# A change to a kernel

A Trainium2 kernel in raw Bass. Each change is traced through the code before it is run; then its result is given, and at the end why.

## The inputs

From the reference program:

~~~python
kernel_name = 'mk_flamingo_gated_d1_seqx_r2_7afba2'
~~~

The reference program's inputs, by name, type and shape:

~~~text
x: float32 [8, 512, 1024]
ctx_2048: float32 [8, 512, 1024]
mask_Bx1x2048_fk1: float32 [8, 1, 1024]
g_xattn: float32 [1]
g_ffn: float32 [1]
L0_xattn_Wq: float32 [512, 512]
L0_xattn_bq: float32 [512]
L0_xattn_Wk: float32 [512, 512]
L0_xattn_bk: float32 [512]
L0_xattn_Wv: float32 [512, 512]
L0_xattn_bv: float32 [512]
L0_ffn_input2: float32 [1024, 1024]
L0_ffn_scale: float32 []
L0_ffn_scale1: float32 []
~~~

## The kernel

This version passes the check below. Parts that the changes do not touch are left out, as marked.

~~~python
from contextlib import ExitStack
import concourse.bass as bass
from concourse import mybir
ALU = mybir.AluOpType
ACT = mybir.ActivationFunctionType
AX = mybir.AxisListType.X
F32 = mybir.dt.float32
F32R = mybir.dt.float32r
BF16 = mybir.dt.bfloat16
U32 = mybir.dt.uint32
P = 128
HALF = 512
EPS = 1e-5
NEG_Q, NEG_K = 8000.0, 125.0
EXPONENT_BITS = 0x7F800000
F8_MIN_NORMAL = 2.0 ** -6
ROUND_TO_4_BITS = 1.5 * 2.0 ** 20
F8_OVERFLOW = 2.0 ** 120 / 1.8
def counted(value):
    return not isinstance(value, int) or value > 0
def flamingo_gated_layer(nc, x, ctx, mask, g_xattn, g_ffn, Wq, bq, Wk, bk, Wv, bv, W2, scale, scale1, out):
    B, C, T = x.shape
    S = ctx.shape[2]
    HEADS, D = 16, C // 16
    CB = C // P
    QH = P // D
    QUADS = C // P
    NQ = B * QUADS
    SJ = S // P
    TH = T // HALF
    TC = HALF // P
    KC = T // P
    INV_SQRT_D = 1.0 / float(D) ** 0.5
# ... lines 34 to 36 left out
    q_scr = nc.dram_tensor("q_scr", [2, B * C, T], F32, kind="Internal").ap()
    k_scr = nc.dram_tensor("k_scr", [2, B * C, S], F32, kind="Internal").ap()
    v_scr = nc.dram_tensor("v_scr", [NQ, S, P], F32, kind="Internal").ap()
    inv_scr = nc.dram_tensor("inv_scr", [TH, QH, HALF], F32, kind="Internal").ap()
    qx_scr = nc.dram_tensor("qx_scr", [2, B, T], F32, kind="Internal").ap()
    kx_scr = nc.dram_tensor("kx_scr", [4, B, S], F32, kind="Internal").ap()
    ctxs = ExitStack()
    with ctxs:
        def sem(name, stack=ctxs):
            return stack.enter_context(nc.semaphore(name))
        def sb(name, shape, dt, stack=ctxs):
            return stack.enter_context(nc.sbuf_tensor(name, shape, dt))
        def pb(name, shape, dt, stack=ctxs):
            return stack.enter_context(nc.psum_tensor(name, shape, dt))
# ... lines 51 to 59 left out
        def f8_step(step, y, big, q, isnan):
            if step == 0:
                return nc.vector.tensor_scalar(big.bitcast(U32), y.bitcast(U32), EXPONENT_BITS, None, ALU.bitwise_and)
            if step == 1:
                return nc.vector.tensor_scalar(big, big, F8_MIN_NORMAL, ROUND_TO_4_BITS, ALU.max, ALU.mult)
            if step == 2:
                return nc.vector.tensor_tensor(y, y, big, ALU.add)
            if step == 3:
                return nc.vector.tensor_tensor(q, y, big, ALU.subtract)
            if step == 4:
                return nc.vector.tensor_scalar(isnan, q, F8_OVERFLOW, 0.0, ALU.mult, ALU.mult)
            return nc.vector.tensor_tensor(q, q, isnan, ALU.add)
        STG = 4
# ... lines 73 to 154 left out
        den_done = sem("den_done")
        o_copied = sem("o_copied")
        den_copied = sem("den_copied")
        den_moved = sem("den_moved")
        inv_done = sem("inv_done")
        inv_moved = sem("inv_moved")
        inv_spread = sem("inv_spread")
        tm_loaded = sem("tm_loaded")
        res_loaded = [sem(f"res_loaded{i}") for i in range(2)]
        norm_done = sem("norm_done")
        rs2_done = sem("rs2_done")
        y8_turned = sem("y8_turned")
        ffn_done = sem("ffn_done")
        ffn_added = sem("ffn_added")
        out_stored = sem("out_stored")
        last_done = sem("last_done")
# ... lines 171 to 198 left out
        with ExitStack() as at:
            NSLOT = 2 * SJ * QH
            KX, KS = 98, 100
            PR = 4
            XLEAD = 19
# ... lines 204 to 210 left out
            o_raw = sb("o_raw", [P, TH, HALF], F32, at)
            den = sb("den", [P, HALF], F32, at)
            inv_b = sb("inv_b", [P, TH, HALF], F32, at)
# ... lines 214 to 222 left out
            NB, NB_LAST = len(bank), 5
            GK = CB * 2
            GV = SJ
            G = 2 * GK + GV
            G_MAX = 12
            def slots_of_group(g):
                first = XLEAD + 4 * (g - G_MAX)
                return range(first, min(first + 4, NSLOT)) if g >= G_MAX else range(0)
            def bank_of_group(g, more):
                return bank[g % NB] if more else bank[g % NB_LAST]
            def first(b):
                return isinstance(b, int) and b == 0
            def w_bank(n, cb):
                return bank[(4, 4, 0)[n] + cb]
            def run_batches(eng, batch):
                batch(0, True)
                if B > 2:
                    with eng.Fori(1, B - 1) as b:
                        batch(b, True)
                batch(B - 1, False)
            STACK_DMAS = 4
            NORM_STEPS = 15
            def real(n):
                return not isinstance(n, int) or 0 <= n < NQ
            def loads_of_parity(m, p):
                return 8 * (m - p) + 16
            def maxima_at(n, k):
                return (n + 1, 1, k - XLEAD) if k >= XLEAD else (n, 0, k + NSLOT - XLEAD)
            def s_bank_of(n, k):
                return s_bank[(NSLOT * n + k) % NB3]
            F_JOBS = {23: "max1", 31: "ffn0", 47: "ffn1", 55: "max0"}
            DEN_AT = {35: 0, 39: 1, 43: 2}
            DEN_AFTER = {3: 3, 7: 4, 11: 5}
            NG = 6
            SUM_OF_GROUP = (2, 1, 3, 6, 5, 7)
            GROUP_OF_SUM = {1: 1, 2: 0, 3: 2, 5: 4, 6: 3, 7: 5}
            MERGED = (0, 4)
            JOBS = []
            for k in range(NSLOT):
# ... lines 262 to 264 left out
            JOB_AT = {job: at_ for at_, job in enumerate(JOBS)}
            def x_bank_of(n, kind, k):
                return x_bank[(len(JOBS) * n + JOB_AT[kind, k]) % NB3]
            def quad_of_job(n, kind, k):
                if kind == "tile":
                    return maxima_at(n, k)[0]
                return {"ffn0": n - 2, "ffn1": n - 2, "max1": n, "max0": n + 1}[kind]
# ... lines 272 to 285 left out
                    if was in ("ffn0", "ffn1"):
                        return ffn_added, 2 * m + (was == "ffn1") + 1
                    return max_copied, 2 * m + (was == "max1") + 1
            def tile_of_max(i):
                return i // 32, i % 32 // 8, i % 8 // 2, i % 2
            LAST = NQ - 1
            FFN_AT = (31, 47)
            def ordinary(m):
                return real(m) and m != LAST
            def run_periods(period):
                for n in range(NQ + 2):
                    period(n, n % 2)
            with nc.Block() as block:
                @block.gpsimd
                def _(pool):
                    def invert_std(b):
                        pool.wait_ge(ve_done, b + 1)
                        nc.gpsimd.tensor_tensor(rstd[:, :], ve[:, :], neg_half[:, :], ALU.pow).then_inc(rstd_done, 1)
                    def batch(b, more):
                        for e in range(2 * GK):
                            if e == GK and more:
                                invert_std(b + 1)
                            pool.wait_ge(qk_hi, b * 2 * GK + e + 1)
                            if counted(32 * (b * (2 * GK // STG) + e // STG)):
                                pool.wait_ge(qk_stored[e % STG], 32 * (b * (2 * GK // STG) + e // STG))
                            g = e if e < GK else e + GV
                            nc.gpsimd.tensor_tensor(stage_lo[:, e % STG], stage[:, g % STG], stage_hi[:, e % STG].bitcast(F32),
                                                    ALU.subtract).then_inc(qk_lo, 1)
                    def wait_stage_free():
                        for i in range(STG):
                            pool.wait_ge(v_stored[i], 16 * B * (GV // STG))
                            pool.wait_ge(qk_stored[i], 32 * B * (2 * GK // STG))
                    def wait_sum_free(n, r):
                        m, was = (n, r - 4) if r >= 4 else (n - 1, r + 4)
                        if m < 0:
                            return
                        if was in MERGED:
                            pool.wait_ge(merged[was // 4], 16 * (m + 1))
                        else:
                            pool.wait_ge(den_done, NG * m + GROUP_OF_SUM[was] + 1)
                    def add_pair(n, r):
                        a = 2 * r % PR
                        wait_sum_free(n, r)
                        for h in range(QH):
                            pool.wait_ge(exp_done, NSLOT * n + 2 * QH * r + QH + h + 1)
                            nc.gpsimd.tensor_tensor(sums[r % 4][:, h], probs[:, a, h], probs[:, a + 1, h],
                                                    ALU.add).then_inc(pair_done, 1)
                    def merge(n, th):
                        pool.wait_ge(pair_done, QH * (SJ * n + 4 * th + 2))
                        pool.dma_start(sums[1], sums[0], accum_op=ALU.add).then_inc(merged[th], 16)
                    def weigh(m):
                        if counted(NORM_STEPS * m):
                            pool.wait_ge(norm_done, NORM_STEPS * m)
                        pool.wait_ge(o_copied, 2 * (m + 1))
                        pool.wait_ge(inv_spread, 16 * 2 * (m + 1))
                        nc.gpsimd.tensor_tensor(y[:, :], o_raw[:, :, :].rearrange("p a t -> p (a t)"),
                                                inv_b[:, :, :].rearrange("p a t -> p (a t)"), ALU.mult).then_inc(norm_done, 1)
                    def add_residual(m, p):
                        pool.wait_ge(norm_done, NORM_STEPS * m + 1)
                        pool.wait_ge(res_loaded[p], loads_of_parity(m, p))
                        nc.gpsimd.tensor_tensor(res[p][:, :], res[p][:, :], y[:, :], ALU.add).then_inc(norm_done, 1)
                    def period(n, p):
                        for r in range(SJ):
                            if n == 0 and r == 0:
                                wait_stage_free()
                            if real(n) and (n, r) != (LAST, SJ - 1):
                                add_pair(n, r)
                            if real(n) and r % 4 == 1:
                                merge(n, r // 4)
                            if r == 3 and ordinary(n - 1):
                                weigh(n - 1)
                                add_residual(n - 1, 1 - p)
                            if r == 4 and real(n - 1):
                                if n - 1 == LAST:
                                    pool.wait_ge(last_done, 10)
                                else:
                                    pool.wait_ge(norm_done, NORM_STEPS * (n - 1) + 6)
                                nc.gpsimd.tensor_tensor(rs2[:, :], ve2[:, :], neg_half[:, 0:1], ALU.pow).then_inc(rs2_done, 1)
                    pool.memset(ident_f[:, :], 0.0).then_inc(ident_done, 1)
                    pool.wait_ge(ident_done, 1)
                    pool.affine_select(out=ident_f[:, :], in_=ident_f[:, :], compare_op=ALU.not_equal, fill=1.0,
                                       base=0, pattern=[[-1, P]], channel_multiplier=1).then_inc(ident_done, 1)
                    pool.memset(ones[:, :], 1.0).then_inc(ident_done, 1)
                    pool.memset(neg_half[:, :], -0.5).then_inc(ident_done, 1)
                    nc.gpsimd.memset(neg_max[:, :].bitcast(F32), 0.0).then_inc(init_done, 1)
                    pool.wait_ge(ident_done, 4)
                    invert_std(0)
                    run_batches(pool, batch)
                    run_periods(period)
                @block.sync
                def _(sp):
                    def load_mask(b):
                        sp.dma_start(m_b[:, :], mask[b, 0, :].partition_broadcast(P)).then_inc(m_loaded, 16)
# ... lines 379 to 413 left out
                    def wait_stored(b):
                        for i in range(STG):
                            sp.wait_ge(v_stored[i], 16 * (b + 1) * (GV // STG))
                            sp.wait_ge(qk_stored[i], 32 * (b + 1) * (2 * GK // STG))
                    def stack_k(m, p):
# ... lines 419 to 425 left out
                        for at_, part in ((0, 0), (D, 1), (2 * D, 0)):
                            sp.dma_start(k_st[p][at_:at_ + D, :, :].bitcast(F32), k_part[part]).then_inc(k_stacked, 16)
                        sp.dma_start(k_st[p][96:KS, :, :].bitcast(F32), kx_scr[:, bass.ds(m // QUADS, 1), :].broadcast_to((4, QH, S))).then_inc(k_stacked, 16)
                    def stack_q(m, th, p):
                        if m > 0 and m % QUADS == 0 and th == 0:
                            wait_stored(m // QUADS)
                        if m >= 2:
                            sp.wait_ge(scores_ready, NSLOT * (m - 2) + 32 * (th + 1))
                            sp.wait_ge(x_ready, NSLOT * (m - 1))
                        q_part = [q_scr[part, bass.ds(m * P, P), :].rearrange("(h d) (a t) -> d a h t", d=D, a=TH) for part in range(2)]
                        for at_, part in ((0, 0), (D, 0), (2 * D, 1)):
                            sp.dma_start(q_st[p][at_:at_ + D, th, :, :].bitcast(F32), q_part[part][:, th]).then_inc(q_stacked[th], 16)
                        row = qx_scr[:, bass.ds(m // QUADS, 1), th * HALF:(th + 1) * HALF]
                        sp.dma_start(q_st[p][96:98, th, :, :].bitcast(F32), row.broadcast_to((2, QH, HALF))).then_inc(q_stacked[th], 16)
                    def load_v(m, p):
                        if counted(2 * SJ * (m - 1)):
                            sp.wait_ge(pv_done, 2 * SJ * (m - 1))
                        sp.dma_start(v_t[p][:, :, :], v_scr[bass.ds(m, 1), :, :].rearrange("o (j s) d -> s (o j) d", s=P)).then_inc(v_loaded[p], 16)
                    def move_den(m, th):
                        sp.wait_ge(den_copied, 2 * m + th + 1)
                        sp.dma_start(den_c[:, :], den[0:P:D, :]).then_inc(den_moved, 16)
                    def move_inv(m, th):
                        sp.wait_ge(inv_done, 2 * (2 * m + th + 1))
                        sp.dma_start(inv_scr[th].rearrange("h (u v) -> (h u) v", u=D), inv_c[:, :]).then_inc(inv_moved, 16)
                    def spread_inv(m, th):
                        sp.wait_ge(inv_moved, 16 * (2 * m + th + 1))
                        if counted(NORM_STEPS * (m - 1) + 1):
                            sp.wait_ge(norm_done, NORM_STEPS * (m - 1) + 1)
                        sp.dma_start(inv_b[:, th, :], inv_scr[th].unsqueeze(1).broadcast_to((QH, D, HALF))).then_inc(inv_spread, 16)
                    def load_tm(m):
                        if counted(16 * 2 * m):
                            sp.wait_ge(inv_spread, 16 * 2 * m)
                        for th in range(TH):
                            row = mask[m // QUADS, :, th * HALF:(th + 1) * HALF]
                            sp.dma_start(tm_c[:, th, :], row.broadcast_to((QH, HALF))).then_inc(tm_loaded, 16)
                    def turn_y8(m):
                        sp.wait_ge(norm_done, NORM_STEPS * (m + 1))
                        if counted(m):
                            sp.wait_ge(ffn_done, 2 * m)
                        sp.dma_start_transpose(y8_t[:, :, :], y8[:, :]).then_inc(y8_turned, 16)
                    def set_max(m, th, p):
                        sp.wait_ge(max_copied, 2 * m + th + 1)
                        sp.dma_start(q_st[p][KX:KS, th, :, :].bitcast(F32), max_rows[:, :].bitcast(F32)).then_inc(max_set, 16)
                    def turn_last():
                        for h in range(2):
                            sp.wait_ge(last_done, 10 + F8_STEPS * (h + 1))
                            if h == 0:
                                sp.wait_ge(ffn_done, 2 * LAST)
                            sp.dma_start_transpose(y8_t[:, 4 * h:4 * h + 4, :], y8[:, h * HALF:(h + 1) * HALF]).then_inc(last_turned[h], 16)
                    def store_last(p):
                        for h in range(2):
                            s = slice(h * HALF, (h + 1) * HALF)
                            sp.wait_ge(ffn_added, 2 * LAST + h + 1)
                            sp.dma_start(out_rows[bass.ds(LAST * P, P), s], res[p][:, s]).then_inc(half_stored[h], 16)
                    def load_res(m, p):
                        if counted(16 * (m - 1)):
                            sp.wait_ge(out_stored, 16 * (m - 1))
                        sp.dma_start(res[p][:, :], x_rows[bass.ds(m * P, P), :]).then_inc(res_loaded[p], 16)
                    def store(m, p):
                        sp.wait_ge(ffn_added, 2 * (m + 1))
                        sp.dma_start(out_rows[bass.ds(m * P, P), :], res[p][:, :]).then_inc(out_stored, 16)
                    def period(n, p):
                        if n > 0 and real(n + 1):
                            stack_k(n + 1, 1 - p)
                            stack_q(n + 1, 1, 1 - p)
                        if ordinary(n - 1):
                            move_den(n - 1, 1)
                            load_res(n - 1, 1 - p)
                        if ordinary(n - 2):
                            turn_y8(n - 2)
                        if ordinary(n - 1):
                            move_inv(n - 1, 1)
                        if real(n):
                            set_max(n, 1, p)
                        if ordinary(n - 1):
                            spread_inv(n - 1, 1)
                        if real(n):
                            load_tm(n)
                        if real(n + 1):
                            load_v(n + 1, 1 - p)
                        if real(n) and real(n + 2):
                            stack_q(n + 2, 0, p)
                        if real(n):
                            move_den(n, 0)
                        if ordinary(n - 2):
                            store(n - 2, p)
                        if real(n):
                            move_inv(n, 0)
                        if real(n + 1):
                            set_max(n + 1, 0, 1 - p)
                        if real(n):
                            spread_inv(n, 0)
                        if n == LAST:
                            load_res(n, p)
                        if n - 2 == LAST:
                            turn_last()
                            store_last(p)
                    sp.dma_start(m_rows[:, :], mask.rearrange("b o t -> (b o) t")).then_inc(mask_loaded, 16)
# ... lines 524 to 536 left out
                    for r in range(1, 4):
                        sp.dma_start(kx_scr[r].rearrange("b (u v) -> b u v", v=64),
                                     kc[:, min(r, 2) - 1, :].bitcast(F32).unsqueeze(1).broadcast_to((B, S // 64, 64))).then_inc(stored, 16)
                    run_batches(sp, batch)
                    run_periods(period)
                    sp.wait_ge(out_stored, 16 * LAST)
                    for i in range(2):
                        sp.wait_ge(half_stored[i], 16)
                @block.scalar
                def _(act):
                    def load_ctx(b):
                        act.wait_ge(clo_done, b * CB)
                        for cb in range(CB):
                            act.dma_start(c_raw[:, cb], ctx[b, cb * P:(cb + 1) * P, :]).then_inc(c_loaded[cb], 16)
                    def load_x(b):
                        act.wait_ge(xlo_done, b * CB)
                        for cb in range(CB):
                            act.dma_start(x_raw[:, cb], x[b, cb * P:(cb + 1) * P, :]).then_inc(x_loaded[cb], 16)
                    def load_w2(b):
                        if counted(b):
                            act.wait_ge(w2_done, b)
                        act.dma_start(w2f[:, :, :], W2[bass.ds(b * (W2B * P), W2B * P), :].rearrange("(a p) n -> p a n", p=P)).then_inc(w2_loaded, 16)
                    def split_ctx(b):
                        if counted(b * G - GK):
                            act.wait_ge(group_done, b * G - GK)
                        for cb in range(CB):
                            act.wait_ge(c_loaded[cb], 16 * (b + 1))
                            nc.scalar.activation(c_hi[:, cb], c_raw[:, cb], ACT.Copy).then_inc(chi_done, 1)
                    def high(b, g):
                        e = g if g < GK else g - GV
                        act.wait_ge(evacuated, b * G + g + 1)
                        if counted(32 * (b * (2 * GK // STG) + e // STG)):
                            act.wait_ge(qk_stored[e % STG], 32 * (b * (2 * GK // STG) + e // STG))
                        nc.scalar.activation(stage_hi[:, e % STG], stage[:, g % STG], ACT.Copy).then_inc(qk_hi, 1)
                    def high_w(n):
                        for cb in range(CB):
                            act.wait_ge(w_turned, n * CB + cb + 1)
                            nc.scalar.activation(w_hi[w_names[n]][:, cb], w_bank(n, cb)[:, :], ACT.Copy).then_inc(hi_done, 1)
                    def begin():
                        high_w(1)
                        for g in range(GK // 2):
                            high(0, g)
                        high_w(2)
                        act.wait_ge(gates_loaded, 64)
                        nc.scalar.activation(gt[:, 0:2], gl[:, 0:2], ACT.Tanh).then_inc(tanh_done, 1)
                        act.wait_ge(stored, 16 * 5)
                        load_w2(0)
# ... lines 584 to 608 left out
                    def exp(n, k):
                        c, h = k // QH, k % QH
                        if h == 0:
                            if counted(2 * SJ * n + c - PR + 1):
                                act.wait_ge(pv_done, 2 * SJ * n + c - PR + 1)
                            if counted(SJ * n + c // 2 - PR // 2 + 1):
                                act.wait_ge(pair_done, QH * SJ * n + QH * (c // 2 - PR // 2 + 1))
                        act.wait_ge(scores_ready, NSLOT * n + k + 1)
                        nc.scalar.activation(probs[:, c % PR, h, :], s_bank_of(n, k)[:, :], ACT.Exp).then_inc(exp_done, 1)
                    def copy_o(m, th):
                        act.wait_ge(pv_done, 2 * SJ * m + SJ * (th + 1))
                        if counted(NORM_STEPS * (m - 1) + 1):
                            act.wait_ge(norm_done, NORM_STEPS * (m - 1) + 1)
                        nc.scalar.activation(o_raw[:, th], o_bank[:, :], ACT.Copy).then_inc(o_copied, 1)
                    def copy_den(m, th):
                        act.wait_ge(den_done, NG * m + 3 * (th + 1))
                        if counted(16 * (2 * m + th)):
                            act.wait_ge(den_moved, 16 * (2 * m + th))
                        nc.scalar.activation(den[:, :], d_bank[:, :], ACT.Copy).then_inc(den_copied, 1)
                    def copy_max(n, m, th, k):
                        act.wait_ge(max_turned, 2 * m + th + 1)
                        if counted(16 * (2 * m + th)):
                            act.wait_ge(max_set, 16 * (2 * m + th))
                        nc.scalar.activation(max_rows[:, :], x_bank_of(n, f"max{th}", k)[0:2 * QH * TC, 0:P],
                                             ACT.Copy).then_inc(max_copied, 1)
                    def scale_rstd(m):
                        act.wait_ge(rs2_done, m + 1)
                        nc.scalar.activation(rss[:, :], scl[:, :], ACT.Copy, scale=rs2[:, 0:1]).then_inc(norm_done, 1)
                        act.wait_ge(norm_done, NORM_STEPS * m + 7)
                        nc.scalar.activation(nb2[:, :], mv2[:, 0:1], ACT.Copy, scale=rss[:, 1:2]).then_inc(norm_done, 1)
                    def normalize_last(m, p):
                        act.wait_ge(rs2_done, m + 1)
                        nc.scalar.activation(rss[:, :], scl[:, :], ACT.Copy, scale=rs2[:, 0:1]).then_inc(last_normed, 1)
                        act.wait_ge(last_normed, 1)
                        nc.scalar.activation(nb2[:, :], mv2[:, 0:1], ACT.Copy, scale=rss[:, 1:2]).then_inc(last_normed, 1)
                        act.wait_ge(last_normed, 2)
                        for h in range(2):
                            s = slice(h * HALF, (h + 1) * HALF)
                            nc.scalar.activation(y[:, s], res[p][:, s], ACT.Identity, bias=nb2[:, 0:1],
                                                 scale=rss[:, 0:1]).then_inc(last_normed, 1)
                    def normalize(m, p):
                        act.wait_ge(norm_done, NORM_STEPS * m + 8)
                        nc.scalar.activation(y[:, :], res[p][:, :], ACT.Identity, bias=nb2[:, 0:1],
                                             scale=rss[:, 0:1]).then_inc(norm_done, 1)
                    def period(n, p):
                        for k in range(NSLOT):
                            if real(n):
                                exp(n, k)
                            if k == 3 and ordinary(n - 1):
                                copy_o(n - 1, 1)
                            if k == 12 and ordinary(n - 1):
                                copy_den(n - 1, 1)
                            if k == 23 and real(n):
                                copy_max(n, n, 1, 23)
                            if k == 35 and real(n):
                                copy_o(n, 0)
                            if k == 44 and real(n):
                                copy_den(n, 0)
                            if k == 50 and ordinary(n - 1):
                                scale_rstd(n - 1)
                            if k == 51 and ordinary(n - 1):
                                normalize(n - 1, 1 - p)
                            if k == 55 and real(n + 1):
                                copy_max(n, n + 1, 0, 55)
                        if n - 1 == LAST:
                            normalize_last(LAST, 1 - p)
# ... lines 675 to 740 left out
                    def scores(n, p, k):
                        th, j, h = k // 32, k % 32 // QH, k % QH
                        if j == 0 and h == 0:
                            pe.wait_ge(max_set, 16 * (2 * n + th + 1))
                        if counted(NSLOT * n + k - NB3 + 1):
                            pe.wait_ge(exp_done, NSLOT * n + k - NB3 + 1)
                        else:
                            pe.wait_ge(evacuated, (B - 1) * G + 4 * NB_LAST + k + 1)
                        nc.tensor.matmul(s_bank_of(n, k)[:, :], k_st[p][0:KS, h, j * P:(j + 1) * P],
                                         q_st[p][0:KS, th, h, :], start=True, stop=True).then_inc(scores_ready, 1)
                    def wait_bank(n, kind, k):
                        free, count = freed(n, kind, k)
                        if free is not None and counted(count):
                            pe.wait_ge(free, count)
# ... lines 755 to 794 left out
                    def denominators_last():
                        pe.wait_ge(exp_done, NSLOT * (LAST + 1))
                        for c in (2 * SJ - 2, 2 * SJ - 1):
                            for h in range(QH):
                                last = nc.tensor.matmul(d_bank[D * h:D * (h + 1), :], ones[:, :], probs[:, c % PR, h, :],
                                                        start=False, stop=(c == 2 * SJ - 1))
                        last.then_inc(den_done, 1)
# ... lines 802 to 813 left out
                    def turn_max(n, k, m, th):
                        pe.wait_ge(negmax_done, 3 * (2 * m + th + 1))
                        wait_bank(n, f"max{th}", k)
                        nc.tensor.matmul(x_bank_of(n, f"max{th}", k)[:, 0:P], neg_max[:, :], ident_r[:, :], start=True,
                                         stop=True).then_inc(max_turned, 1)
                    def ffn(n, k, m, half):
                        pe.wait_ge(y8_turned, 16 * (m + 1))
                        wait_bank(n, f"ffn{half}", k)
                        for kc in range(KC):
                            last = nc.tensor.matmul(x_bank_of(n, f"ffn{half}", k)[:, :], y8_t[:, kc, :],
                                                    w2q[:, kc, half * HALF:(half + 1) * HALF],
                                                    start=(kc == 0), stop=(kc == KC - 1))
                        last.then_inc(ffn_done, 1)
                    def slot(n, p, k):
                        m, odd, i = maxima_at(n, k)
                        if real(n):
                            scores(n, p, k)
                        if real(m):
                            scores_for_max(n, k, m, (p + odd) % 2, i)
                        if k % 4 == 3:
                            if k >= 7 and real(n):
                                times_v(n, p, (k - 7) // 4)
                            if k < 7 and real(n - 1):
                                times_v(n - 1, 1 - p, 15)
                        if k in DEN_AT and real(n):
                            denominators(n, DEN_AT[k])
                        if k in DEN_AFTER and real(n - 1):
                            if (n - 1, DEN_AFTER[k]) == (LAST, NG - 1):
                                denominators_last()
                            else:
                                denominators(n - 1, DEN_AFTER[k])
                        if k == 23 and real(n):
                            turn_max(n, k, n, 1)
                        if k == 55 and real(n + 1):
                            turn_max(n, k, n + 1, 0)
                        if k in FFN_AT and ordinary(n - 2):
                            ffn(n, k, n - 2, FFN_AT.index(k))
                    def period(n, p):
                        for k in range(NSLOT):
                            slot(n, p, k)
                        if n - 2 == LAST:
                            ffn_last(n)
# ... lines 856 to 863 left out
                def _(dve):
                    def low_ctx(b):
                        for cb in range(CB):
                            dve.wait_ge(chi_done, b * CB + cb + 1)
                            nc.vector.tensor_tensor(c_lo[:, cb], c_raw[:, cb], c_hi[:, cb].bitcast(F32),
                                                    ALU.subtract).then_inc(clo_done, 1)
# ... lines 870 to 909 left out
                    def normalize(b):
                        dve.wait_ge(rstd_done, b + 1)
                        for cb in range(CB):
                            nc.vector.tensor_scalar(xn[:, cb], x_raw[:, cb], mv[:, cb, 0:1], rstd[:, cb:cb + 1],
                                                    ALU.subtract, ALU.mult).then_inc(xn_done, 1)
                    n_chain = [0]
                    def chain(ins):
                        n_chain[0] += 1
                        ins.then_inc(chain_done, 1)
                        dve.wait_ge(chain_done, n_chain[0])
                    def low_w(n):
                        for cb in range(CB):
                            dve.wait_ge(hi_done, n * CB + cb + 1)
                            nc.vector.tensor_tensor(w_lo[w_names[n]][:, cb], w_bank(n, cb)[:, :],
                                                    w_hi[w_names[n]][:, cb].bitcast(F32), ALU.subtract).then_inc(lo_done, 1)
                    def setup():
# ... lines 926 to 928 left out
                        nc.vector.tensor_scalar(kx[:, :], m_rows[:, :], 1.0, -NEG_K, ALU.subtract, ALU.mult).then_inc(extra_done, 1)
                        nc.vector.tensor_scalar(kc[:, 0, :], m_rows[:, 0:64], 0.0, NEG_K, ALU.mult, ALU.add).then_inc(extra_done, 1)
                        nc.vector.tensor_scalar(kc[:, 1, :], m_rows[:, 0:64], 0.0, 1.0, ALU.mult, ALU.add).then_inc(extra_done, 1)
                        dve.wait_ge(m_turned, 1)
                        nc.vector.tensor_copy(sm_cols[:, :], bank[3][:, 0:B * SJ]).then_inc(m_copied, 1)
                        dve.wait_ge(m_copied, 1)
                    def gates():
                        dve.wait_ge(tanh_done, 1)
                        chain(nc.vector.tensor_copy(g1[:, :], gt[:, 0:1]))
                        chain(nc.vector.tensor_copy(scl[:, 0:1], gl[:, 2:3]))
                        chain(nc.vector.tensor_scalar(scl[:, 1:2], gl[:, 2:3], -1.0, None, ALU.mult))
                        chain(nc.vector.tensor_copy(scl1[:, :], gl[:, 3:4]))
                        chain(nc.vector.reciprocal(gt[:, 2:4], gl[:, 2:4]))
                        chain(nc.vector.tensor_tensor(gt[:, 2:3], gt[:, 2:3], gt[:, 3:4], ALU.mult))
                        chain(nc.vector.tensor_tensor(g2[:, :], gt[:, 1:2], gt[:, 2:3], ALU.mult))
# ... lines 944 to 954 left out
                    def batch(b, more):
                        dve.wait_ge(m_loaded, 16 * (b + 1))
                        if counted(b * G):
                            dve.wait_ge(evacuated, b * G)
                        nc.vector.tensor_scalar(m_bs[:, :], m_b[:, :], INV_SQRT_D, None, ALU.mult).then_inc(mbs_done, 1)
                        if first(b):
                            begin()
# ... lines 962 to 987 left out
                    def max_and_evacuate(b, g):
                        slots = slots_of_group(g)
                        for k in slots[:CB - 1]:
                            slot(-1, 1, k)
                        evacuate(b, g, False)
                        for k in slots[CB - 1:]:
                            slot(-1, 1, k)
                    def maximum(n, m, i, k):
                        th, h, tc, sh = tile_of_max(i)
                        if i % 32 == 0:
                            if counted(3 * (2 * m + th - 1)):
                                dve.wait_ge(negmax_done, 3 * (2 * m + th - 1))
                        dve.wait_ge(x_ready, NSLOT * m + i + 1)
                        at = h * TC + tc
                        nc.vector.tensor_reduce(part_max[:, th, sh, at:at + 1], x_bank_of(n, "tile", k)[:, :], AX,
                                                ALU.max).then_inc(max_done, 2)
                    def negate_max(m, th):
                        done = 3 * (2 * m + th)
                        dve.wait_ge(max_done, 2 * NSLOT * m + 2 * 32 * (th + 1))
                        dve.wait_ge(init_done, 1)
                        if counted(done):
                            dve.wait_ge(negmax_done, done)
                        nc.vector.tensor_tensor(row_max[:, :], part_max[:, th, 0], part_max[:, th, 1], ALU.max).then_inc(negmax_done, 1)
                        dve.wait_ge(negmax_done, done + 1)
                        if counted(2 * m + th):
                            dve.wait_ge(max_turned, 2 * m + th)
                        R = QH * TC
                        nc.vector.tensor_scalar(neg_max[:, 0:R], row_max[:, :], -1.0, None, ALU.mult).then_inc(negmax_done, 1)
                        dve.wait_ge(negmax_done, done + 2)
                        nc.vector.scalar_tensor_tensor(neg_max[:, R:2 * R], row_max[:, :], -1.0, neg_max[:, 0:R].bitcast(F32),
                                                       ALU.mult, ALU.subtract).then_inc(negmax_done, 1)
                    def invert(m, th):
                        done = 2 * (2 * m + th)
                        dve.wait_ge(den_moved, 16 * (2 * m + th + 1))
                        if counted(16 * (2 * m + th)):
                            dve.wait_ge(inv_moved, 16 * (2 * m + th))
                        nc.vector.reciprocal(inv_c[:, :], den_c[:, :]).then_inc(inv_done, 1)
                        dve.wait_ge(inv_done, done + 1)
                        dve.wait_ge(tm_loaded, 16 * TH * (m + 1))
                        nc.vector.scalar_tensor_tensor(inv_c[:, :], inv_c[:, :], g1[:, 0:1], tm_c[:, th], ALU.mult,
                                                       ALU.mult).then_inc(inv_done, 1)
                    def norm(m, p, step):
                        x1 = res[p]
                        dve.wait_ge(norm_done, NORM_STEPS * m + step)
                        if step in (2, 3):
                            ins = nc.vector.bn_stats(st2[:, step - 2], x1[:, (step - 2) * HALF:(step - 1) * HALF])
                        elif step == 4:
                            ins = nc.vector.bn_aggr(mv2[:, :], st2[:, :, :])
                        elif step == 5:
                            if counted(m):
                                dve.wait_ge(rs2_done, m)
                            ins = nc.vector.tensor_scalar(ve2[:, :], mv2[:, 1:2], EPS, None, ALU.add)
                        else:
                            if step == 12:
                                dve.wait_ge(y8_turned, 16 * m)
                            ins = f8_step(step - 9, y[:, :], big[:, :], y8[:, :], isnan[:, :])
                        ins.then_inc(norm_done, 1)
                    def add_ffn(n, m, p, half, k):
                        s = slice(half * HALF, (half + 1) * HALF)
                        dve.wait_ge(ffn_done, 2 * m + half + 1)
                        nc.vector.scalar_tensor_tensor(res[p][:, s], x_bank_of(n, f"ffn{half}", k)[:, :], g2[:, 0:1],
                                                       res[p][:, s], ALU.mult, ALU.add).then_inc(ffn_added, 1)
                    def finish_last(m, p):
                        x1 = res[p]
                        a, b = slice(0, HALF), slice(HALF, T)
                        dve.wait_ge(norm_done, NORM_STEPS * m)
                        dve.wait_ge(o_copied, 2 * m + 1)
                        dve.wait_ge(inv_spread, 16 * (2 * m + 1))
                        nc.vector.tensor_tensor(y[:, a], o_raw[:, 0], inv_b[:, 0], ALU.mult).then_inc(last_done, 1)
                        dve.wait_ge(last_done, 1)
                        dve.wait_ge(res_loaded[p], loads_of_parity(m, p))
                        nc.vector.tensor_tensor(x1[:, a], x1[:, a], y[:, a], ALU.add).then_inc(last_done, 1)
                        dve.wait_ge(last_done, 2)
                        nc.vector.bn_stats(st2[:, 0], x1[:, a]).then_inc(last_done, 1)
                        dve.wait_ge(pv_done, 2 * SJ * (m + 1))
                        nc.vector.scalar_tensor_tensor(y[:, b], o_bank[:, :], g1[:, 0:1], m_b[:, b], ALU.mult,
                                                       ALU.mult).then_inc(last_done, 1)
                        dve.wait_ge(den_done, NG * (m + 1))
                        nc.vector.reciprocal(inv_b[:, 1], d_bank[:, :]).then_inc(last_done, 1)
                        dve.wait_ge(last_done, 5)
                        nc.vector.tensor_tensor(y[:, b], y[:, b], inv_b[:, 1], ALU.mult).then_inc(last_done, 1)
                        dve.wait_ge(last_done, 6)
                        nc.vector.tensor_tensor(x1[:, b], x1[:, b], y[:, b], ALU.add).then_inc(last_done, 1)
                        dve.wait_ge(last_done, 7)
                        nc.vector.bn_stats(st2[:, 1], x1[:, b]).then_inc(last_done, 1)
                        dve.wait_ge(last_done, 8)
                        nc.vector.bn_aggr(mv2[:, :], st2[:, :, :]).then_inc(last_done, 1)
                        dve.wait_ge(last_done, 9)
                        dve.wait_ge(rs2_done, m)
                        nc.vector.tensor_scalar(ve2[:, :], mv2[:, 1:2], EPS, None, ALU.add).then_inc(last_done, 1)
                    def round_last(m):
                        for h in range(2):
                            s = slice(h * HALF, (h + 1) * HALF)
                            dve.wait_ge(last_normed, 3 + h)
                            for step in range(F8_STEPS):
                                dve.wait_ge(last_done, 10 + F8_STEPS * h + step)
                                if step == 3:
                                    dve.wait_ge(y8_turned, 16 * m)
                                f8_step(step, y[:, s], big[:, s], y8[:, s], isnan[:, s]).then_inc(last_done, 1)
                    NORM_AT = {43: (2, 3), 44: (4,), 45: (5,), 59: (9, 10)}
                    NORM_AT_2 = {3: (11,), 11: (12,), 19: (13, 14)}
                    def slot(n, p, k):
                        m, odd, i = maxima_at(n, k)
                        if real(m):
                            maximum(n, m, i, k)
                        if k == 19 and real(n):
                            negate_max(n, 1)
                        if k == 51 and real(n + 1):
                            negate_max(n + 1, 0)
                        if k in FFN_AT and real(n - 2):
                            add_ffn(n, n - 2, p, FFN_AT.index(k), k)
                        if k == 23 and ordinary(n - 1):
                            invert(n - 1, 1)
                        if k == 55 and real(n):
                            invert(n, 0)
                        if ordinary(n - 1):
                            for step in NORM_AT.get(k, ()):
                                norm(n - 1, 1 - p, step)
                        if ordinary(n - 2):
                            for step in NORM_AT_2.get(k, ()):
                                norm(n - 2, p, step)
                    def period(n, p):
                        for k in range(NSLOT):
                            if n - 1 == LAST and k == 23:
                                finish_last(LAST, 1 - p)
                            slot(n, p, k)
                        if n - 1 == LAST:
                            round_last(LAST)
                    setup()
                    low_ctx(0)
# ... lines 1118 to 1120 left out
_INS = ['x', 'ctx_2048', 'mask_Bx1x2048_fk1', 'g_xattn', 'g_ffn', 'L0_xattn_Wq', 'L0_xattn_bq', 'L0_xattn_Wk',
        'L0_xattn_bk', 'L0_xattn_Wv', 'L0_xattn_bv', 'L0_ffn_input2', 'L0_ffn_scale', 'L0_ffn_scale1']
def kernel(**inputs):
# ... lines 1124 to 1129 left out
    for name in _INS:
        a = _np.ascontiguousarray(inputs[name])
        arrays[f"in_{name}_dram"] = a
        args.append(nc.dram_tensor(f"in_{name}_dram", a.shape, _mybir.dt.from_np(a.dtype), kind="ExternalInput").ap())
    shape = arrays["in_x_dram"].shape
    args.append(nc.dram_tensor("out_0_dram", shape, _mybir.dt.float32, kind="ExternalOutput").ap())
# ... lines 1136 to 1139 left out
~~~

## The check

Each version is built for the chip and then run in the instruction-level simulator with its race detector on. The run must end, and the outputs must be finite and agree with the reference within bounds. A version can fail by a data race, a semaphore race, a deadlock, NaN or inf, wrong values, a read of memory that it has not written, or a refusal by the build. The simulator fills memory that was never written with NaN and refuses most reads of bytes that still belong to an earlier tile.

## Change 1, to the kernel above

~~~diff
--- before.py
+++ after.py
@@ -158,9 +158,10 @@
         den_moved = sem("den_moved")
         inv_done = sem("inv_done")
         inv_moved = sem("inv_moved")
-        inv_spread = sem("inv_spread")
+        inv_spread = [sem(f"inv_spread{i}") for i in range(TH)]
         tm_loaded = sem("tm_loaded")
         res_loaded = [sem(f"res_loaded{i}") for i in range(2)]
+        half_weighed = sem("half_weighed")
         norm_done = sem("norm_done")
         rs2_done = sem("rs2_done")
         y8_turned = sem("y8_turned")
@@ -250,9 +251,9 @@
                 return (n + 1, 1, k - XLEAD) if k >= XLEAD else (n, 0, k + NSLOT - XLEAD)
             def s_bank_of(n, k):
                 return s_bank[(NSLOT * n + k) % NB3]
-            F_JOBS = {23: "max1", 31: "ffn0", 47: "ffn1", 55: "max0"}
-            DEN_AT = {35: 0, 39: 1, 43: 2}
-            DEN_AFTER = {3: 3, 7: 4, 11: 5}
+            F_JOBS = {23: "max1", 39: "ffn0", 51: "ffn1", 55: "max0"}
+            DEN_AT = {27: 0, 35: 1, 43: 2, 59: 3}
+            DEN_AFTER = {3: 4, 11: 5}
             NG = 6
             SUM_OF_GROUP = (2, 1, 3, 6, 5, 7)
             GROUP_OF_SUM = {1: 1, 2: 0, 3: 2, 5: 4, 6: 3, 7: 5}
@@ -289,7 +290,7 @@
             def tile_of_max(i):
                 return i // 32, i % 32 // 8, i % 8 // 2, i % 2
             LAST = NQ - 1
-            FFN_AT = (31, 47)
+            FFN_AT = (39, 51)
             def ordinary(m):
                 return real(m) and m != LAST
             def run_periods(period):
@@ -333,14 +334,21 @@
                     def merge(n, th):
                         pool.wait_ge(pair_done, QH * (SJ * n + 4 * th + 2))
                         pool.dma_start(sums[1], sums[0], accum_op=ALU.add).then_inc(merged[th], 16)
-                    def weigh(m):
-                        if counted(NORM_STEPS * m):
-                            pool.wait_ge(norm_done, NORM_STEPS * m)
-                        pool.wait_ge(o_copied, 2 * (m + 1))
-                        pool.wait_ge(inv_spread, 16 * 2 * (m + 1))
-                        nc.gpsimd.tensor_tensor(y[:, :], o_raw[:, :, :].rearrange("p a t -> p (a t)"),
-                                                inv_b[:, :, :].rearrange("p a t -> p (a t)"), ALU.mult).then_inc(norm_done, 1)
+                    def weigh(m, th):
+                        pool.wait_ge(o_copied, 2 * m + th + 1)
+                        pool.wait_ge(inv_spread[th], 16 * (m + 1))
+                        if th == 0:
+                            if m > 0:
+                                pool.wait_ge(norm_done, NORM_STEPS * (m - 1) + 13)
+                            done = half_weighed
+                        else:
+                            if m > 0:
+                                pool.wait_ge(norm_done, NORM_STEPS * m)
+                            done = norm_done
+                        nc.gpsimd.tensor_tensor(y[:, th * HALF:(th + 1) * HALF], o_raw[:, th], inv_b[:, th],
+                                                ALU.mult).then_inc(done, 1)
                     def add_residual(m, p):
+                        pool.wait_ge(half_weighed, m + 1)
                         pool.wait_ge(norm_done, NORM_STEPS * m + 1)
                         pool.wait_ge(res_loaded[p], loads_of_parity(m, p))
                         nc.gpsimd.tensor_tensor(res[p][:, :], res[p][:, :], y[:, :], ALU.add).then_inc(norm_done, 1)
@@ -352,8 +360,10 @@
                                 add_pair(n, r)
                             if real(n) and r % 4 == 1:
                                 merge(n, r // 4)
+                            if r == 1 and ordinary(n - 1):
+                                weigh(n - 1, 0)
                             if r == 3 and ordinary(n - 1):
-                                weigh(n - 1)
+                                weigh(n - 1, 1)
                                 add_residual(n - 1, 1 - p)
                             if r == 4 and real(n - 1):
                                 if n - 1 == LAST:
@@ -449,12 +459,15 @@
                         sp.dma_start(inv_scr[th].rearrange("h (u v) -> (h u) v", u=D), inv_c[:, :]).then_inc(inv_moved, 16)
                     def spread_inv(m, th):
                         sp.wait_ge(inv_moved, 16 * (2 * m + th + 1))
-                        if counted(NORM_STEPS * (m - 1) + 1):
+                        if m > 0 and th == 0:
+                            sp.wait_ge(half_weighed, m)
+                        if m > 0 and th == 1:
                             sp.wait_ge(norm_done, NORM_STEPS * (m - 1) + 1)
-                        sp.dma_start(inv_b[:, th, :], inv_scr[th].unsqueeze(1).broadcast_to((QH, D, HALF))).then_inc(inv_spread, 16)
+                        sp.dma_start(inv_b[:, th, :], inv_scr[th].unsqueeze(1).broadcast_to((QH, D, HALF))).then_inc(inv_spread[th], 16)
                     def load_tm(m):
                         if counted(16 * 2 * m):
-                            sp.wait_ge(inv_spread, 16 * 2 * m)
+                            sp.wait_ge(inv_spread[0], 16 * m)
+                            sp.wait_ge(inv_spread[1], 16 * m)
                         for th in range(TH):
                             row = mask[m // QUADS, :, th * HALF:(th + 1) * HALF]
                             sp.dma_start(tm_c[:, th, :], row.broadcast_to((QH, HALF))).then_inc(tm_loaded, 16)
@@ -491,14 +504,13 @@
                         if ordinary(n - 1):
                             move_den(n - 1, 1)
                             load_res(n - 1, 1 - p)
+                        if ordinary(n - 1):
+                            move_inv(n - 1, 1)
+                            spread_inv(n - 1, 1)
+                        if real(n):
+                            set_max(n, 1, p)
                         if ordinary(n - 2):
                             turn_y8(n - 2)
-                        if ordinary(n - 1):
-                            move_inv(n - 1, 1)
-                        if real(n):
-                            set_max(n, 1, p)
-                        if ordinary(n - 1):
-                            spread_inv(n - 1, 1)
                         if real(n):
                             load_tm(n)
                         if real(n + 1):
@@ -507,14 +519,12 @@
                             stack_q(n + 2, 0, p)
                         if real(n):
                             move_den(n, 0)
+                            move_inv(n, 0)
+                            spread_inv(n, 0)
                         if ordinary(n - 2):
                             store(n - 2, p)
-                        if real(n):
-                            move_inv(n, 0)
                         if real(n + 1):
                             set_max(n + 1, 0, 1 - p)
-                        if real(n):
-                            spread_inv(n, 0)
                         if n == LAST:
                             load_res(n, p)
                         if n - 2 == LAST:
@@ -617,7 +627,9 @@
                         nc.scalar.activation(probs[:, c % PR, h, :], s_bank_of(n, k)[:, :], ACT.Exp).then_inc(exp_done, 1)
                     def copy_o(m, th):
                         act.wait_ge(pv_done, 2 * SJ * m + SJ * (th + 1))
-                        if counted(NORM_STEPS * (m - 1) + 1):
+                        if m > 0 and th == 0:
+                            act.wait_ge(half_weighed, m)
+                        if m > 0 and th == 1:
                             act.wait_ge(norm_done, NORM_STEPS * (m - 1) + 1)
                         nc.scalar.activation(o_raw[:, th], o_bank[:, :], ACT.Copy).then_inc(o_copied, 1)
                     def copy_den(m, th):
@@ -1052,7 +1064,7 @@
                         a, b = slice(0, HALF), slice(HALF, T)
                         dve.wait_ge(norm_done, NORM_STEPS * m)
                         dve.wait_ge(o_copied, 2 * m + 1)
-                        dve.wait_ge(inv_spread, 16 * (2 * m + 1))
+                        dve.wait_ge(inv_spread[0], 16 * (m + 1))
                         nc.vector.tensor_tensor(y[:, a], o_raw[:, 0], inv_b[:, 0], ALU.mult).then_inc(last_done, 1)
                         dve.wait_ge(last_done, 1)
                         dve.wait_ge(res_loaded[p], loads_of_parity(m, p))
@@ -1085,7 +1097,7 @@
                                     dve.wait_ge(y8_turned, 16 * m)
                                 f8_step(step, y[:, s], big[:, s], y8[:, s], isnan[:, s]).then_inc(last_done, 1)
                     NORM_AT = {43: (2, 3), 44: (4,), 45: (5,), 59: (9, 10)}
-                    NORM_AT_2 = {3: (11,), 11: (12,), 19: (13, 14)}
+                    NORM_AT_2 = {3: (11,), 11: (12,), 27: (13, 14)}
                     def slot(n, p, k):
                         m, odd, i = maxima_at(n, k)
                         if real(m):
@@ -1094,12 +1106,12 @@
                             negate_max(n, 1)
                         if k == 51 and real(n + 1):
                             negate_max(n + 1, 0)
+                        if k == 19 and ordinary(n - 1):
+                            invert(n - 1, 1)
+                        if k == 51 and real(n):
+                            invert(n, 0)
                         if k in FFN_AT and real(n - 2):
                             add_ffn(n, n - 2, p, FFN_AT.index(k), k)
-                        if k == 23 and ordinary(n - 1):
-                            invert(n - 1, 1)
-                        if k == 55 and real(n):
-                            invert(n, 0)
                         if ordinary(n - 1):
                             for step in NORM_AT.get(k, ()):
                                 norm(n - 1, 1 - p, step)
~~~

### Trace

1. The hunks, in order.
   - `inv_spread` becomes a list of TH semaphores, and `half_weighed` is new.
   - `F_JOBS` and `FFN_AT` move the FFN jobs from slots 31/47 to 39/51. `DEN_AT` becomes {27:0, 35:1, 43:2, 59:3} and `DEN_AFTER` becomes {3:4, 11:5}.
   - Pool `weigh` is split by half (`y`, `o_raw`, `inv_b`). Half 0 runs at r == 1 and signals `half_weighed`; half 1 runs at r == 3 and signals `norm_done`. `add_residual` gains a wait.
   - SP `spread_inv` and `load_tm` get new waits.
   - SP period: `move_inv`/`spread_inv` come earlier, and `turn_y8` comes after `set_max`.
   - ACT `copy_o` waits by half.
   - DVE `finish_last` waits on `inv_spread[0]`.
   - `NORM_AT_2` moves steps (13, 14) from slot 19 to slot 27.
   - DVE `slot` moves `invert` from 23/55 to 19/51, before `add_ffn`.

2. Constants. `NSLOT = 2 * SJ * QH`, and the 32-slot halves give NSLOT = 64, QH = 4, SJ = 8. TH = 2, LAST = NQ - 1, NORM_STEPS = 15.

3. Semaphore lists. Uses of `inv_spread` are in `weigh` (`inv_spread[th]`, 16(m+1)), `spread_inv`, `load_tm` and `finish_last`. Each half is incremented by 16 once per quad, so quad m ends at 16(m+1). In `load_tm(m)`, 16m on both halves equals the old 32m on one. For LAST only half 0 is spread, and `finish_last` waits for 16(LAST+1) on index 0, which agrees.

4. Can half 0 of `weigh` overwrite `y` while DVE still reads it? The wait is `NORM_STEPS * (m - 1) + 13`, which is met after step 12. The steps are `f8_step(step - 9, ...)`: step 11 writes `y`, step 12 is `tensor_tensor(q, y, big, ALU.subtract)`, and steps 13 and 14 touch only `q` and `isnan`. So `y` is free at 13. Half 1 waits for 15m, which is later still. `add_residual` waits for both halves.

5. Are `o_raw` and `inv_b` protected by half? `copy_o(m, 0)` and `spread_inv(m, 0)` wait for `half_weighed` m, that is, for `weigh(m-1, 0)`. Half 1 waits for 15(m-1)+1, the increment of `weigh(m-1, 1)`. For m = LAST, half 0 needs `half_weighed` = LAST, supplied by `weigh(LAST-1, 0)` in Pool period LAST at r == 1. Each reader is covered.

6. Can Pool stall a cycle at r == 1 in period n? `weigh(n-1, 0)` needs `o_copied` from ACT slot 35 of period n-1, `spread_inv(n-1, 0)` from SP period n-1, and `norm_done` 15(n-2)+13 from DVE slot 11 of period n. Exp first needs pair r = 2 at k = 32, and DVE slot 11 does not depend on it. At r == 3, `weigh(n-1, 1)` needs 15(n-1), now reached at DVE slot 27. Exp first needs pair r = 4 at k = 48, and `add_pair(n, 3)` is issued before the weighing. Middle periods advance.

7. SP order. `spread_inv(n-1, 1)` precedes `set_max(n, 1)`. It needs DVE slot 19's `invert`, whose `den_moved` comes from ACT slot 12 and PE slot 11. DVE issues `negate_max(n, 1)` first in that slot, so PE slot 23 can turn. `turn_y8(n-2)` needs DVE slot 27 and feeds PE slot 39. DVE slot 51 `invert(n, 0)` needs `den_moved` from ACT slot 44, after PE slot 43. No loop appears here.

8. Denominators. The group order on PE is 27, 35, 43, 59, 3, 11, so `den_done` still counts 0 to 5 in order. Group 3 at slot 59 uses sum 6, whose exps end at k = 55. Its protection against `copy_den(n, 0)` reading `d_bank` sits in `denominators`, which is left out. `freed` and the body that builds `JOBS` are also partly left out. `F_JOBS` and `FFN_AT` agree with each other on 39 and 51.

9. The tail of DVE, period n = LAST + 1. The unchanged lines are `if n - 1 == LAST and k == 23:` / `finish_last(LAST, 1 - p)` / `slot(n, p, k)`. `finish_last` begins `dve.wait_ge(norm_done, NORM_STEPS * m)` with m = LAST, so it asks for 15·LAST. Who supplies the last increments for quad LAST-1?

10. Count for quad LAST-1, starting from 15(LAST-1).
    - `weigh` half 1 gives +1 and `add_residual` +2.
    - Steps 2 to 5 give +6.
    - ACT `scale_rstd` gives +7 and +8, and `normalize` +9.
    - Steps 9 and 10 at DVE slot 59 of period LAST give +11.
    - In period LAST+1, step 11 at slot 3 gives +12 and step 12 at slot 11 gives +13.
    - Steps 13 and 14 come from `NORM_AT_2 = {3: (11,), 11: (12,), 27: (13, 14)}`, at slot 27 of the same period, since `ordinary(n - 2)` holds for LAST-1.

    The required value is 15(LAST-1)+15 at slot 23, and the value then is 15(LAST-1)+13.

11. Can another engine add the missing two? Pool's `weigh`/`add_residual` for LAST are guarded by `ordinary(n - 1)`, which excludes LAST. ACT `scale_rstd` and `normalize` have the same guard, and the last quad uses `last_normed` and `last_done`. Only DVE's steps 13 and 14 remain. They sit behind the blocked wait in the DVE stream: each engine has one instruction stream, and the Trainium skill's VectorE queue is strict FIFO, so nothing from slot 27 overtakes. Before the change these steps were at slot 19, ahead of slot 23, which closed the wait.

12. Consequences. SP in period LAST+1 also waits in `turn_y8(LAST-1)` for 15·LAST and stops. PE slot 39 waits for `y8_turned`. Nothing clears the state.

13. Weighing. The early half-0 weighing and the `inv_spread` split close on their printed waits. The group 3 timing rests partly on unseen lines and gives no visible fault. The DVE self-wait in period LAST+1 is certain on every schedule, since an engine waits for increments that its own later instructions make. The forecast is a deadlock near the end of the run, with `norm_done` two short.

Verdict before the run: it deadlocks (chance of passing: 3 in 100).

### Result

The version deadlocked.

~~~text
DeadlockException: Deadlock detected!
simulate(): machine quiescent with 10 timeline(s) still parked — deadlock:
  Core 0: DVE waits for an instruction of its own.
  The program has branches, so an instruction said to be still to come may never run.
  Core 0: DVE is stuck at I-31890 (EventSemaphore, just before kernel.py:1068): norm_done (Sem182) is 463 and must be >= 465. DVE I-31913 (TensorScalarPtr, kernel.py:70) would add 1, but comes 13 instructions after this wait, on the same engine; 1 more instruction would add to it.
  Core 0: PE is stuck at I-25335 (EventSemaphore, just before kernel.py:835): y8_turned (Sem184) is 480 and must be >= 496. SP I-5126 (DmaTransposeAnt, kernel.py:478) would add 16, but comes 1 instruction after I-5125, where SP is stuck.
  Core 0: ACT is stuck at I-11417 (Activation, kernel.py:653): rs2_done (Sem183) is 31 and must be >= 32. PL I-3128 (TensorTensor, kernel.py:373) would add 1, but PL is stuck at it.
  Core 0: SP is stuck at I-5125 (EventSemaphore, just before kernel.py:478): norm_done (Sem182) is 463 and must be >= 465. DVE I-31913 (TensorScalarPtr, kernel.py:70) would add 1, but comes 13 instructions after
~~~

## Trying a fix

Steps 9 to 11 found it: `finish_last`, issued before slot 23, waits for `norm_done` 465 (15·31) and reads 463, the two missing increments being DVE's own steps 13 and 14 at slot 27. A repair must issue `finish_last` after slot 27; restoring slot 19 would undo a move the change intended.

~~~diff
--- before.py
+++ after.py
@@ -1121,5 +1121,5 @@
                     def period(n, p):
                         for k in range(NSLOT):
-                            if n - 1 == LAST and k == 23:
+                            if n - 1 == LAST and k == 28:
                                 finish_last(LAST, 1 - p)
                             slot(n, p, k)
~~~

With `finish_last` before slot 28, slot 27 has issued steps 13 and 14 and `norm_done` can reach 465. Its other producers, such as PE slots 7 and 11, do not wait for the FFN at slot 39, and `add_ffn` for quad 30 uses the other `res` buffer. No count changes. The risk is a second fault in the left-out `denominators`, `freed` or `ffn_last`, hidden until now by the deadlock; 31 quads of norm steps nearly completed, which makes it small. Chance of passing: 88 in 100.

The patched version passed the check.

The run confirms that the self-wait was the last obstacle in the simulator; the patched version was not run on a chip. The patch cures the fault and keeps every line of change 1. It gives up starting `finish_last` ahead of slots 23 to 27. "A repair must issue `finish_last` after slot 27" is too strong: steps 13 and 14 at slot 22 would also precede it. "PE slots 7 and 11" names one slot wrongly: in period LAST + 1 the last `times_v` of quad LAST, on which the `pv_done` wait rests, is issued at PE slot 3, the last denominators at slot 11, and slot 7 issues nothing. Both slots come before slot 39, so the argument stands.

## Why change 1 failed

The rule is program order: an engine cannot pass a wait that only its own later instructions meet. The code and the message show it, and the Trainium skill's strict FIFO for VectorE, on its page "TensorE: Matmul & The Clock Gate", agrees. In the passing kernel the entry `19: (13, 14)` of `NORM_AT_2` put both steps ahead of the call. A chip would hang as well (not run).

The trace in hindsight. The forecast was right. Steps 9 to 11 decided it and hold, and step 12 also foresaw the SP and PE stops. Step 8 left the protection of group 3 at slot 59 open because `denominators` and the job list are not fully printed. The patched version keeps that placement and passes, which settles the doubt for the simulator only. The early half-0 weighing of steps 4 to 6 also stays in the patched version.

To carry over. When a change moves semaphore-raising steps to a later slot of an unrolled schedule, recount every wait on that semaphore, on the other engines too but first in the same engine's stream, and above all in special code for the last item inserted at a fixed slot.
